# A change to a kernel

A Trainium2 kernel in Tile for eight cores. Each change is traced through the code before it is run; then its result is given, and at the end why.

## The inputs

From the reference program:

~~~python
kernel_name = 'mk_sandwich_d1_jaxref_r2_9a5a61'
~~~

The reference program's inputs, by name, type and shape, before any split over the cores:

~~~text
L0_attn_x: bfloat16 [2, 4096, 512]
L0_attn_w_qkv: bfloat16 [1536, 512]
L0_attn_w_proj: bfloat16 [512, 512]
L0_attn_b_proj: bfloat16 [512]
L0_ffn_Wq: bfloat16 [512, 512]
L0_ffn_Wk: bfloat16 [512, 512]
L0_ffn_Wv: bfloat16 [512, 512]
L0_ffn_Wqa: bfloat16 [512, 64]
L0_ffn_Wqb: bfloat16 [64, 512]
L0_ffn_Wka: bfloat16 [512, 64]
L0_ffn_Wkb: bfloat16 [64, 512]
L0_ffn_Wg1a: bfloat16 [512, 16]
L0_ffn_Wg1b: bfloat16 [16, 512]
L0_ffn_bg1: bfloat16 [512]
L0_ffn_Wg2a: bfloat16 [512, 16]
L0_ffn_Wg2b: bfloat16 [16, 512]
L0_ffn_bg2: bfloat16 [512]
L0_ffn_We: bfloat16 [512, 4]
L0_ffn_Wga: bfloat16 [512, 64]
L0_ffn_Wgb: bfloat16 [64, 512]
L0_ffn_norm_w: bfloat16 [64]
L0_ffn_Wo: bfloat16 [512, 512]
~~~

## The kernel

This version passes the check below.

~~~python
from concourse import mybir, bass
import concourse.tile as tile
from concourse.libnrt import get_dma_mask_from_physical, logical_to_physical_core_id
F = mybir.ActivationFunctionType
A = mybir.AluOpType
X = mybir.AxisListType
f32 = mybir.dt.float32
bf = mybir.dt.bfloat16
NCH = 8
P = 128
D = 512
GROUPS = [list(range(8))]
LN_EPS = 1e-5
ATT_EPS = 1.1920928955078125e-07
P_ATT = "L0_attn_"
P_FFN = "L0_ffn_"
def input_shard_spec():
    return {"L0_attn_x": ("core_a", ("core_b", "hbm"), None)}
def kernel(tc, ins, outs):
    nc = tc.nc
    v, s, g, pe, sy = nc.vector, nc.scalar, nc.gpsimd, nc.tensor, nc.sync
    out = outs[0]
    pid = nc.vector.partition_id()
    def order(prev, cur):
        if prev is not None:
            tc.add_manual_dep(
                cur.ins,
                prev.ins.name,
                mybir.DependencyInfo(mybir.DependencyClass.NoSync, mybir.DependencyReason.DATA),
                reason="psum group order",
            )
        return cur
    with tc.sbuf_pool(name="const", bufs=1) as cp, \
            tc.sbuf_pool(name="work", bufs=4) as wp, \
            tc.psum_pool(name="pmm", bufs=6) as pm, \
            tc.psum_pool(name="pacc", bufs=1) as pa:
        def mm(shape=(P, 512), dt=f32):
            return pm.tile(list(shape), dt, tag="mm", name="mm")
        def pipe(fn, n, lag=1, live=()):
            live, i, step = list(live), len(live), 0
            while live or i < n:
                if i < n and step % lag == 0:
                    live.append(fn(i))
                    i += 1
                step += 1
                keep = []
                for t in live:
                    try:
                        next(t)
                        keep.append(t)
                    except StopIteration:
                        pass
                live = keep
        def send_to(cc, sem, src_ap, dst_of, targets, acquire):
            for arm in tc.SwitchCoreId([mybir.EngineType.Pool], n=128):
                rank = arm.logical % 8
                def phys(r):
                    return logical_to_physical_core_id(arm.logical - rank + r) % 128
                for t in targets(rank):
                    cc.remote_dma(dst_of(rank), src_ap, remote_sem=sem, pid=phys(t) % 8, routing_id=arm.pa.rid,
                                  dma_engine_mask=get_dma_mask_from_physical(phys(rank), phys(t)))
                if not targets(rank):
                    cc.wait_entry_barrier(synchronizes=[])
                total = sum(bin(get_dma_mask_from_physical(phys(r), phys(rank))).count("1") for r in range(8) if rank in targets(r))
                if total:
                    cc.wait_inc(sem, total, acquire=acquire)
        early = tc.sbuf_pool(name="early", bufs=1)
        er = early.__enter__()
        xs = cp.tile([P, NCH, D], bf, name="xs")
        xv = ins["L0_attn_x"][0].rearrange("(c p) d -> p c d", p=P)
        wraw = er.tile([P, 16, D], bf, name="wraw")
        wqkv = ins["L0_attn_w_qkv"].rearrange("(o p) d -> p o d", p=P)
        def xload(i):
            sy.dma_start(out=xs[:, 2 * i:2 * i + 2, :], in_=xv[:, 2 * i:2 * i + 2, :])
        xload(0)
        sy.dma_start(out=wraw[:, 4:8, :], in_=wqkv[:, 4:8, :])
        sy.dma_start(out=wraw[:, 8:12, :], in_=wqkv[:, 8:12, :])
        for i in range(1, 4):
            xload(i)
        sy.dma_start(out=wraw[:, 0:4, :], in_=wqkv[:, 0:4, :])
        sy.dma_start(out=wraw[:, 12:16, :], in_=ins["L0_attn_w_proj"].rearrange("(o p) d -> p o d", p=P))
        def wload(name):
            t = cp.tile([P, 4, D], bf, name="w_" + name)
            sy.dma_start(out=t[:], in_=ins[P_FFN + name].rearrange("(k p) d -> p k d", p=P))
            return t
        wsm = cp.tile([P, 4, 260], bf, name="wsm")
        v.memset(wsm[:], 0.0)
        with nc.allow_non_contiguous_dma(reason="small weights"):
            for nm, c0, w in (("Wqa", 0, 64), ("Wka", 64, 64), ("Wga", 128, 64), ("Wg1a", 192, 16), ("Wg2a", 224, 16), ("We", 256, 4)):
                sy.dma_start(out=wsm[:, :, c0:c0 + w], in_=ins[P_FFN + nm].rearrange("(k p) d -> p k d", p=P))
        xT = cp.tile([P, 4, NCH * P], bf, name="xT")
        for c in range(2, NCH):
            sy.dma_start_transpose(out=xT[:, :, c * P:(c + 1) * P], in_=xs[:, c, :])
        wb = cp.tile([P, 5, D], bf, name="wb")
        v.memset(wb[:], 0.0)
        wbq, wbk, wbg, wbz1, wbz2 = [wb[:, i, :] for i in range(5)]
        sy.dma_start(out=wb[0:64, 0, :], in_=ins[P_FFN + "Wqb"][:])
        sy.dma_start(out=wb[64:128, 1, :], in_=ins[P_FFN + "Wkb"][:])
        sy.dma_start(out=wb[0:64, 2, :], in_=ins[P_FFN + "Wgb"][:])
        sy.dma_start(out=wb[64:80, 3, :], in_=ins[P_FFN + "Wg1b"][:])
        sy.dma_start(out=wb[80:81, 3, :], in_=ins[P_FFN + "bg1"][:].unsqueeze(0))
        sy.dma_start(out=wb[96:112, 4, :], in_=ins[P_FFN + "Wg2b"][:])
        sy.dma_start(out=wb[112:113, 4, :], in_=ins[P_FFN + "bg2"][:].unsqueeze(0))
        bpc = cp.tile([P, 4], bf, name="bpc")
        with nc.allow_non_contiguous_dma(reason="bias column"):
            sy.dma_start(out=bpc[:], in_=ins["L0_attn_b_proj"].rearrange("(k p) -> p k", p=P))
        bpr = cp.tile([1, D], bf, name="bpr")
        sy.dma_start(out=bpr[:], in_=ins["L0_attn_b_proj"][:].unsqueeze(0))
        nw = cp.tile([P, 1], bf, name="nw")
        sy.dma_start(out=nw[0:64, :], in_=ins[P_FFN + "norm_w"][:].unsqueeze(1))
        sy.dma_start(out=nw[64:128, :], in_=ins[P_FFN + "norm_w"][:].unsqueeze(1))
        wkv = cp.tile([P, 2, 4, D], bf, name="wkv")
        wq = wload("Wq")
        wo = wload("Wo")
        for i, nm in enumerate(("Wk", "Wv")):
            sy.dma_start(out=wkv[:, i], in_=ins[P_FFN + nm].rearrange("(k p) d -> p k d", p=P))
        ident = cp.tile([P, P], bf, name="ident")
        lmask = cp.tile([P, P], bf, name="lmask")
        tm = cp.tile([P, P], bf, name="tm")
        g.memset(ident[:], 1.0)
        g.affine_select(ident[:], ident[:], pattern=[[-1, P]], compare_op=A.is_equal, fill=0.0, base=0, channel_multiplier=1)
        g.memset(lmask[:], 1.0)
        g.affine_select(lmask[:], lmask[:], pattern=[[1, P]], compare_op=A.is_ge, fill=0.0, base=0, channel_multiplier=-1)
        g.memset(tm[:, 0:64], 1.0 / 16)
        g.affine_select(tm[:, 0:64], tm[:, 0:64], pattern=[[-1, 64]], compare_op=A.is_ge, fill=0.0, base=-1, channel_multiplier=1)
        g.memset(tm[64:128, 0:64], 0.0)
        g.memset(tm[:, 64:128], -1.0 / 16)
        g.affine_select(tm[:, 64:128], tm[:, 64:128], pattern=[[1, 64]], compare_op=A.is_ge, fill=0.0, base=64, channel_multiplier=-1)
        g.memset(tm[0:64, 64:128], 0.0)
        indh = cp.tile([P, 2], bf, name="indh")
        g.memset(indh[:], 0.0)
        g.memset(indh[0:64, 0:1], -1.0 / 16)
        g.memset(indh[64:128, 1:2], -1.0 / 16)
        bmask = cp.tile([P, 4], bf, name="bmask")
        g.memset(bmask[:], 0.0)
        for q in range(4):
            g.memset(bmask[32 * q:32 * q + 32, q:q + 1], 1.0)
        ones1 = cp.tile([1, P], bf, name="ones1")
        g.memset(ones1[:], 1.0)
        onesb = cp.tile([P, P], bf, name="onesb")
        v.memset(onesb[:], 1.0)
        selrow = cp.tile([P, P], bf, name="selrow")
        v.memset(selrow[:], 0.0)
        v.memset(selrow[0:1, 80:81], 1.0)
        v.memset(selrow[0:1, 112:113], 1.0)
        eps = cp.tile([P, 1], f32, name="eps")
        v.memset(eps[:], LN_EPS)
        hpow = cp.tile([P, 16], f32, name="hpow")
        v.memset(hpow[:, 0:8], -0.5)
        v.memset(hpow[:, 8:16], 0.5)
        def rsqrt(dst, var, n, scale=1.0, inv=None, pool=True):
            t = wp.tile([P, 8], f32, tag="rs_t", name="rs_t", bufs=8)
            if pool:
                v.tensor_scalar(t[:, 0:n], var, LN_EPS, None, op0=A.add)
                g.tensor_tensor(dst, t[:, 0:n], hpow[:, 0:n], op=A.pow)
                if inv is not None:
                    g.tensor_tensor(inv, t[:, 0:n], hpow[:, 8:8 + n], op=A.pow)
                return
            act(t[:, 0:n], var, F.Ln, bias=eps[:], scale=float(scale))
            act(dst, t[:, 0:n], F.Exp, scale=-0.5)
        def ln_stats(src, rs, pool=True):
            st = wp.tile([P, 6], f32, tag="ln_st", name="ln_st", bufs=8)
            mv = wp.tile([P, 2], f32, tag="ln_mv", name="ln_mv", bufs=8)
            v.bn_stats(st[:], src)
            v.bn_aggr(mv[:], st[:])
            rsqrt(rs, mv[:, 1:2], 1, pool=pool)
            return mv
        jk = er.tile([P, 4, D], bf, name="jk")
        wmean = er.tile([P, 12], f32, name="wmean")
        first = {}
        def centre(blk):
            for o in range(4):
                r = blk * 4 + o
                if blk == 0:
                    order(first["kk"], v.tensor_scalar(jk[:, o, :], wraw[:, r, :], 1.0 / D, 0.0, op0=A.mult, op1=A.add, accum_out=wmean[:, r:r + 1]))
                elif o < 3:
                    v.tensor_scalar(jk[:, o, :], wraw[:, r, :], 1.0 / D, 0.0, op0=A.mult, op1=A.add, accum_out=wmean[:, r:r + 1])
                else:
                    s.activation(jk[:, o, :], wraw[:, r, :], F.Copy, scale=1.0 / D, accum_out=wmean[:, r:r + 1])
            for o in range(4):
                r = blk * 4 + o
                v.tensor_scalar(wraw[:, r, :], wraw[:, r, :], wmean[:, r:r + 1], None, op0=A.subtract)
        wT = er.tile([P, 4, 2048], bf, name="wT")
        cnt = [0]
        def evac(o_, i_):
            cnt[0] += 1
            if cnt[0] % 2:
                s.copy(o_, i_)
            else:
                first["ev"] = v.tensor_copy(o_, i_)
        def wtrans(blk):
            for i in range(4):
                pt = mm((P, 512), bf)
                for o in range(4):
                    pe.transpose(pt[:, o * P:(o + 1) * P], wraw[:, blk * 4 + o, i * P:(i + 1) * P], ident[:])
                evac(wT[:, i, blk * 512:(blk + 1) * 512], pt[:])
        def transpose4(dst, src):
            pt = mm((P, 4, P), bf)
            for i in range(4):
                pe.transpose(pt[:, i, :], src[:, i * P:(i + 1) * P], ident[:])
            s.copy(dst, pt[:])
        cx0 = pa.tile([P, 2, 256], f32, tag="acc0", name="cx0")
        cx1 = pa.tile([P, 2, 256], f32, tag="acc1", name="cx1")
        cx = [cx0, cx1]
        vx_t = []
        for i in range(4):
            vx = er.tile([P, 4, 129], bf, name=f"vx{i}")
            g.memset(vx[:, :, 128:129], 1.0)
            vx_t.append(vx)
        sdA = cp.tile([P, NCH], f32, name="sdA")
        def x_stats(c):
            st = wp.tile([P, 6], f32, tag="ln_st", name="ln_st", bufs=8)
            mv = wp.tile([P, 2], f32, tag="ln_mv", name="ln_mv", bufs=8)
            rs = wp.tile([P, 1], f32, tag="ln_rs", name="ln_rs", bufs=8)
            order(first.get("ev"), v.bn_stats(st[:], xs[:, c, :]))
            v.bn_aggr(mv[:], st[:])
            rsqrt(rs[:], mv[:, 1:2], 1, inv=sdA[:, c:c + 1])
            return rs
        rs_first = []
        for c in range(2):
            transpose4(xT[:, :, c * P:(c + 1) * P], xs[:, c, :])
            rs_first.append(x_stats(c))
        for blk in (1, 2):
            centre(blk)
            wtrans(blk)
        prev = [None, None]
        lgA = cp.tile([P, NCH, 4], f32, name="lgA")
        def l1a(c):
            ts = slice(c * P, (c + 1) * P)
            if c > 1:
                rs = x_stats(c)
            else:
                rs = rs_first[c]
            if c == 3:
                centre(0)
                for o in range(4):
                    sy.dma_start_transpose(out=wT[:, :, o * P:(o + 1) * P], in_=wraw[:, o, :])
            yield
            yield
            kp = mm()
            for i in range(4):
                pe.matmul(kp[:], lhsT=xT[:, i, ts], rhs=wT[:, i, 512:1024], start=i == 0, stop=i == 3)
            kk = er.tile([P, D], bf, tag="kk", name="kk", bufs=4)
            kki = v.tensor_scalar(kk[:], kp[:], 0.0, rs[:], op0=A.max, op1=A.mult)
            first.setdefault("kk", kki)
            vp = mm()
            for i in range(4):
                pe.matmul(vp[:], lhsT=xT[:, i, ts], rhs=wT[:, i, 1024:1536], start=i == 0, stop=i == 3)
            vx = vx_t[c % 4]
            s.activation(vx[:, :, 0:128], vp[:].rearrange("p (a b) -> p a b", a=4), F.Copy, scale=rs[:])
            ep = mm((P, 4))
            for i in range(4):
                pe.matmul(ep[:], lhsT=xT[:, i, ts], rhs=wsm[:, i, 256:260], start=i == 0, stop=i == 3)
            v.tensor_copy(lgA[:, c, :], ep[:])
            yield
            for gi in range(4):
                m = pe.matmul(cx[gi // 2][:, gi % 2, 0:129], lhsT=kk[:, gi * P:(gi + 1) * P], rhs=vx[:, gi, :],
                              start=(c == 0 and gi % 2 == 0), stop=(c == NCH - 1), skip_group_check=True)
                prev[gi // 2] = order(prev[gi // 2], m)
            yield
        pipe(l1a, NCH, 1)
        w2p = mm((P, 7, 4))
        for cb in range(4):
            for ob_ in range(4):
                pe.matmul(w2p[:, cb, :], lhsT=wraw[:, 12 + ob_, cb * P:(cb + 1) * P], rhs=wsm[:, ob_, 256:260], start=ob_ == 0, stop=ob_ == 3)
        for i in range(4):
            pe.matmul(w2p[:, 4, :], lhsT=onesb[:], rhs=wsm[:, i, 256:260], start=i == 0, stop=i == 3)
        for i in range(4):
            pe.matmul(w2p[0:1, 5, :], lhsT=bpc[:, i:i + 1], rhs=wsm[:, i, 256:260], start=i == 0, stop=i == 3)
        w2f = cp.tile([P, 4, 4], f32, name="w2f")
        w2 = cp.tile([P, 4, 8], bf, name="w2")
        v.tensor_copy(w2f[:], w2p[:, 0:4, :])
        w2c = cp.tile([P, 4, 4], f32, name="w2c")
        swe = cp.tile([P, 4], f32, name="swe")
        v.tensor_copy(swe[:], w2p[:, 4, :])
        bwf = cp.tile([1, 4], f32, name="bwf")
        bw = cp.tile([1, 8], bf, name="bw")
        v.tensor_copy(bwf[:], w2p[0:1, 5, :])
        bwc = cp.tile([1, 4], f32, name="bwc")
        csend = cp.tile([P, 4, 33], bf, name="csend")
        for b in range(2):
            for q in range(4):
                v.tensor_copy(csend[32 * q:32 * q + 32, 2 * b:2 * b + 2, 0:32], cx[b][32 * q:32 * q + 32, :, 32 * q:32 * q + 32])
            v.tensor_copy(csend[:, 2 * b:2 * b + 2, 32:33], cx[b][:, :, 128:129])
        call = er.tile([P, 8, 132], bf, name="call")
        with tc.collective(replica_groups=GROUPS, shared_outs=[call[:]], sems=1) as cc:
            (recv,) = cc.sems
            inc = cc.remote_dma_broadcast_einops(call[:], csend[:].rearrange("p a b -> p (a b)"), remote_sem=recv, repeat="R p f -> S p R f")
            cc.wait_inc(recv, inc, acquire=[call[:]])
        nc.scalar.preload_act_table_set("softplus_and_others")
        qT = er.tile([P, 4, NCH * P], bf, name="qT")
        def qproj(h, gi):
            ts = slice(h * 512, (h + 1) * 512)
            qp = mm()
            for i in range(4):
                pe.matmul(qp[:], lhsT=wT[:, i, gi * P:(gi + 1) * P], rhs=xT[:, i, ts], start=i == 0, stop=i == 3)
            s.activation(qT[:, gi, ts], qp[:], F.Relu)
        wpm = er.tile([P, 4], f32, name="wpm")
        for i in range(4):
            pt = mm((P, 512), bf)
            for o in range(4):
                pe.transpose(pt[:, o * P:(o + 1) * P], wraw[:, 12 + o, i * P:(i + 1) * P], ident[:])
            s.activation(wT[:, i, 1536:2048], pt[:], F.Copy, accum_out=wpm[:, i:i + 1])
        s.activation(wpm[:], wpm[:], F.Copy, scale=-1.0 / D)
        for i in range(4):
            s.activation(wT[:, i, 1536:2048], wT[:, i, 1536:2048], F.Identity, bias=wpm[:, i:i + 1])
        bpm = er.tile([1, 1], f32, name="bpm")
        v.tensor_reduce(out=bpm[:], in_=bpr[:], op=A.add, axis=X.X)
        v.tensor_scalar(bpm[:], bpm[:], -1.0 / D, None, op0=A.mult)
        v.tensor_scalar(bpr[:], bpr[:], bpm[:], None, op0=A.add)
        for gi in range(4):
            qproj(0, gi)
        v.tensor_scalar(wq[:], wq[:], 0.125, None, op0=A.mult)
        v.tensor_scalar(wbq, wbq, 0.125, None, op0=A.mult)
        v.tensor_scalar(sdA[:], sdA[:], ATT_EPS, None, op0=A.mult)
        nwf = cp.tile([P, 1], f32, name="nwf")
        v.tensor_copy(nwf[:], nw[:])
        womean = er.tile([P, 4], f32, name="womean")
        for i in range(4):
            v.tensor_scalar(jk[:, i, :], wo[:, i, :], 1.0 / D, 0.0, op0=A.mult, op1=A.add, accum_out=womean[:, i:i + 1])
        for i in range(4):
            v.tensor_scalar(wo[:, i, :], wo[:, i, :], womean[:, i:i + 1], nwf[:], op0=A.subtract, op1=A.mult)
        with tc.high_priority():
            csum = cp.tile([P, 132], f32, name="csum")
            half = (pid // 4) * (4 * 132)
            v.tensor_reduce(out=csum[:], in_=call[:].rearrange("p r f -> p (r f)")[:, bass.ds(half, 528)].rearrange("p (r f) -> p f r", r=4), op=A.add, axis=X.X)
            bd = cp.tile([P, 4, 4, 33], bf, name="bd")
            for gi in range(4):
                v.tensor_tensor(bd[:, gi], csum[:].rearrange("p (a b) -> p a b", a=4)[:, gi:gi + 1, :].to_broadcast([P, 4, 33]),
                                bmask[:].unsqueeze(2).to_broadcast([P, 4, 33]), op=A.mult)
        g.tensor_tensor(w2c[:], wpm[:].unsqueeze(2).to_broadcast([P, 4, 4]), swe[:].unsqueeze(1).to_broadcast([P, 4, 4]), op=A.mult)
        g.tensor_tensor(w2f[:], w2f[:], w2c[:], op=A.add)
        g.tensor_copy(w2[:, :, 0:4], w2f[:])
        g.tensor_tensor(w2[:, :, 4:8], w2f[:], w2[:, :, 0:4], op=A.subtract)
        g.tensor_scalar(bwc[:], swe[0:1, :], bpm[:], None, op0=A.mult)
        g.tensor_tensor(bwf[:], bwf[:], bwc[:], op=A.add)
        g.tensor_copy(bw[:, 0:4], bwf[:])
        g.tensor_tensor(bw[:, 4:8], bwf[:], bw[:, 0:4], op=A.subtract)
        x1 = xs
        x3T = xT
        abs_ = cp.tile([P, 2, NCH * P], bf, name="abs")
        lgB = cp.tile([P, NCH, 8], f32, name="lgB")
        rs2 = cp.tile([P, NCH], f32, name="rs2")
        rs3 = cp.tile([P, NCH], f32, name="rs3")
        nbm = cp.tile([P, NCH], f32, name="nbm")
        sp1a = cp.tile([P, NCH, D], bf, name="sp1a")
        sp2a = cp.tile([P, NCH, D], bf, name="sp2a")
        sp1, sp2, tabl = [], [], []
        pre = None
        def act(*a_, **k_):
            return order(pre, s.activation(*a_, **k_))
        def l1b(c):
            ts = slice(c * P, (c + 1) * P)
            at = er.tile([P, D], bf, tag="at", name="at", bufs=4)
            for b in range(2):
                op = mm((P, 8, 33))
                for j in range(2):
                    gi = 2 * b + j
                    pe.matmul(op[:, 4 * j:4 * j + 4, :], lhsT=qT[:, gi, ts], rhs=bd[:, gi].rearrange("p a b -> p (a b)"), start=True, stop=True)
                z = wp.tile([P, 8], f32, tag="z", name="z")
                v.tensor_scalar(z[:], op[:, :, 32], sdA[:, c:c + 1], None, op0=A.add)
                v.reciprocal(z[:], z[:])
                v.tensor_tensor(at[:, b * 256:(b + 1) * 256].rearrange("p (a b) -> p a b", a=8), op[:, :, 0:32],
                                z[:].unsqueeze(2).to_broadcast([P, 8, 32]), op=A.mult)
            yield
            if c < 4:
                qproj(1, c)
            aT = er.tile([P, 4, P], bf, tag="aT", name="aT", bufs=8)
            transpose4(aT[:], at)
            yield
            yp = pa.tile([P, 512], f32, tag=f"acc{c % 2}", name="yp")
            pe.matmul(yp[:], lhsT=ones1[:], rhs=bpr[:], start=True, stop=False)
            for i in range(4):
                pe.matmul(yp[:], lhsT=aT[:, i, :], rhs=wT[:, i, 1536:2048], start=False, stop=i == 3)
            ssq = wp.tile([P, 1], f32, tag="ssq", name="ssq", bufs=8)
            sq2 = er.tile([P, D], bf, tag="yn", name="sq2", bufs=2)
            s.activation(sq2[:], yp[:], F.Square, accum_out=ssq[:])
            v.tensor_scalar(ssq[:], ssq[:], 1.0 / D, LN_EPS, op0=A.mult, op1=A.add)
            g.tensor_tensor(rs2[:, c:c + 1], ssq[:], hpow[:, 0:1], op=A.pow)
            yield
            v.scalar_tensor_tensor(x1[:, c, :], in0=yp[:], scalar=rs2[:, c:c + 1], in1=xs[:, c, :], op0=A.mult, op1=A.add)
            yield
            mv = ln_stats(x1[:, c, :], rs3[:, c:c + 1])
            v.tensor_scalar(nbm[:, c:c + 1], mv[:, 0:1], -1.0, None, op0=A.mult)
            xn = er.tile([P, D], bf, tag="kk", name="xn", bufs=4)
            v.tensor_scalar(xn[:], x1[:, c, :], mv[:, 0:1], rs3[:, c:c + 1], op0=A.subtract, op1=A.mult)
            yield
            transpose4(x3T[:, :, ts], xn)
            yield
            lp = mm((P, 264))
            pv = order(None, pe.matmul(lp[:, 256:264], lhsT=ones1[:], rhs=bw[:], start=True, stop=False, skip_group_check=True))
            for i in range(4):
                pv = order(pv, pe.matmul(lp[:, 256:264], lhsT=aT[:, i, :], rhs=w2[:, i, :], start=False, stop=i == 3, skip_group_check=True))
            for m_ in range(2):
                for i in range(4):
                    pv = order(pv, pe.matmul(lp[:, m_ * P:(m_ + 1) * P], lhsT=wsm[:, i, m_ * P:(m_ + 1) * P], rhs=x3T[:, i, ts], start=False, stop=(i == 3 and m_ == 0), skip_group_check=True))
            pv = order(pv, pe.matmul(lp[:, P:2 * P], lhsT=selrow[:], rhs=onesb[:], start=False, stop=True, skip_group_check=True))
            s.copy(abs_[:, :, ts], lp[:, 0:256].rearrange("p (a b) -> p a b", a=2))
            v.tensor_copy(lgB[:, c, :], lp[:, 256:264])
            yield
            for (lst, w_, nm) in ((sp1, wbz1, sp1a), (sp2, wbz2, sp2a)):
                zp = mm()
                pe.matmul(zp[:], lhsT=abs_[:, 1, ts], rhs=w_, start=True, stop=True)
                spt = nm[:, c, :]
                tabl.append(s.activation(spt, zp[:], F.Softplus, scale=-1.0))
                lst.append(spt)
            yield
        pipe(l1b, NCH, 1)
        abT = abs_[:, 0, :]
        smT = abs_[:, 1, :]
        early.__exit__(None, None, None)
        late = tc.sbuf_pool(name="late", bufs=1, reuse_waits="tile")
        dp = late.__enter__()
        ev0 = dp.tile([P, 8 * D], bf, name="ev0")
        g.memset(ev0[:, 0:3900], 0.0)
        g.memset(ev0[:, 0:3900].rearrange("p (a b) -> p a b", a=3)[:, :, 1280:1300], 1.0)
        f1 = tc.sbuf_pool(name="f1", bufs=1, reuse_waits="tile")
        fp = f1.__enter__()
        wk, wv = wkv[:, 0], wkv[:, 1]
        pre = nc.scalar.preload_act_table_set("natural_log_exp_and_others")
        for t in tabl:
            order(t, pre)
        lg = cp.tile([P, NCH, 4], f32, name="lg")
        v.tensor_tensor(lg[:], lgB[:, :, 0:4], lgB[:, :, 4:8], op=A.add)
        v.tensor_tensor(lg[:], lg[:], rs2[:].unsqueeze(2).to_broadcast([P, NCH, 4]), op=A.mult)
        v.tensor_tensor(lg[:], lg[:], lgA[:], op=A.add)
        lt_ = cp.tile([P, NCH, 4], f32, name="lt_")
        v.tensor_tensor(lt_[:], nbm[:].unsqueeze(2).to_broadcast([P, NCH, 4]), swe[:].unsqueeze(1).to_broadcast([P, NCH, 4]), op=A.mult)
        v.tensor_tensor(lg[:], lg[:], lt_[:], op=A.add)
        v.tensor_tensor(lg[:], lg[:], rs3[:].unsqueeze(2).to_broadcast([P, NCH, 4]), op=A.mult)
        lmx = cp.tile([P, NCH], f32, name="lmx")
        v.tensor_reduce(out=lmx[:], in_=lg[:], op=A.max, axis=X.X)
        oh = cp.tile([P, NCH, 4], f32, name="oh")
        v.tensor_tensor(oh[:], lg[:], lmx[:].unsqueeze(2).to_broadcast([P, NCH, 4]), op=A.is_equal)
        ld = cp.tile([P, NCH, 4], f32, name="ld")
        v.tensor_tensor(ld[:], lg[:], lmx[:].unsqueeze(2).to_broadcast([P, NCH, 4]), op=A.subtract)
        act(ld[:], ld[:], F.Exp)
        rw = cp.tile([P, NCH], f32, name="rw")
        v.tensor_reduce(out=rw[:], in_=ld[:], op=A.add, axis=X.X)
        v.reciprocal(rw[:], rw[:])
        ohb = cp.tile([P, NCH, 4], bf, name="ohb")
        v.tensor_copy(ohb[:], oh[:])
        rwoh = cp.tile([P, NCH, 4], bf, name="rwoh")
        v.tensor_tensor(rwoh[:], oh[:], rw[:].unsqueeze(2).to_broadcast([P, NCH, 4]), op=A.mult)
        ohh = cp.tile([P, NCH, 4, 2], bf, name="ohh")
        for h in range(2):
            v.tensor_scalar(ohh[:, :, :, h], oh[:], indh[:, h:h + 1], None, op0=A.mult)
        H = cp.tile([P, 20, 17], f32, name="H")
        v.memset(H[:, :, 16:17], 0.0)
        dd = cp.tile([P, 20, NCH], f32, name="dd")
        tme, m2 = [], []
        mkd = nc.dram_tensor("mkd", [1, NCH, 4, P], bf)
        S = dp.tile([P, NCH - 1, 1280], bf, name="S")
        send = cp.tile([P, 1300], bf, name="send")
        kg1T, kg2T, vs, last_exp = [], [], [], [None]
        def queries(ts):
            qp = mm((P, 4, P))
            pv = None
            for pr in range(4):
                for i in range(4):
                    pv = order(pv, pe.matmul(qp[:, pr, :], lhsT=wq[:, i, pr * P:(pr + 1) * P], rhs=x3T[:, i, ts], start=i == 0, stop=i == 3))
            return qp[:]
        kg2_i = {}
        EARLY = {(0, 2): [0], (1, 2): [1], (2, 2): [2], (6, 2): [3], (6, 3): [4], (7, 3): [5], (7, 4): [6]}
        def early_queries(c, seg):
            for e in EARLY.get((c, seg), []):
                es = slice(e * P, (e + 1) * P)
                s.copy(x3T[:, :, es], queries(es))
        def ph1(c):
            ts = slice(c * P, (c + 1) * P)
            kp = mm()
            for i in range(4):
                pe.matmul(kp[:], lhsT=x3T[:, i, ts], rhs=wk[:, i, :], start=i == 0, stop=i == 3)
            gm = mm()
            pe.matmul(gm[:], lhsT=tm[:], rhs=sp1[c], start=True, stop=True)
            eg = fp.tile([P, D], bf, tag="eg1", name="eg1", bufs=4)
            act(eg[:], gm[:], F.Exp, scale=-1.0)
            kg1 = fp.tile([P, D], bf, tag="kg1", name="kg1", bufs=8)
            v.tensor_tensor(kg1[:], kp[:], eg[:], op=A.mult)
            lp = mm((P, 8, 64))
            pe.matmul(lp[:], lhsT=abT[:, ts], rhs=wbk, start=True, stop=True)
            mx = wp.tile([P, 8], f32, tag="mx", name="mx")
            v.tensor_reduce(out=mx[:], in_=lp[:], op=A.max, axis=X.X)
            ls = fp.tile([P, 8, 64], f32, tag="ls", name="ls", bufs=4)
            s.copy(ls[:], lp[:])
            g.tensor_tensor(ls[:], ls[:], mx[:].unsqueeze(2).to_broadcast([P, 8, 64]), op=A.subtract)
            yield
            tp = mm((4, 2, P), bf)
            pe.transpose(tp[:, 0, :], ohb[:, c, :], ident[:])
            pe.transpose(tp[:, 1, :], rwoh[:, c, :], ident[:])
            oT = dp.tile([4, 2, P], bf, name=f"oT{c}")
            s.copy(oT[:], tp[:])
            sy.dma_start(out=mkd[0, c], in_=oT[:, 1, :])
            hp = mm((P, 20, 2))
            for pr in range(4):
                pe.matmul(hp[:, 4 * pr:4 * pr + 4, :], lhsT=sp2[c][:, pr * P:(pr + 1) * P], rhs=ohh[:, c].rearrange("p a b -> p (a b)"), start=True, stop=True)
                pe.matmul(hp[:, 16 + pr, :], lhsT=sp1[c][:, pr * P:(pr + 1) * P], rhs=indh[:], start=True, stop=True)
            v.tensor_copy(H[:, :, 2 * c:2 * c + 2], hp[:])
            Ep = mm((P, 2, P))
            pe.matmul(Ep[:], lhsT=oT[:, 0, :], rhs=oT[:].rearrange("p a b -> p (a b)"), start=True, stop=True)
            t = dp.tile([P, P], bf, tag="tme", name="tme", bufs=8)
            v.tensor_tensor(t[:], Ep[:, 0, :], tm[:], op=A.mult)
            tme.append(t)
            t = dp.tile([P, P], bf, tag="m2", name="m2", bufs=8)
            v.tensor_tensor(t[:], Ep[:, 1, :], lmask[:], op=A.mult)
            m2.append(t)
            vp = mm()
            for i in range(4):
                pe.matmul(vp[:], lhsT=x3T[:, i, ts], rhs=wv[:, i, :], start=i == 0, stop=i == 3)
            vt = dp.tile([P, D], bf, tag="vt", name="vt", bufs=8)
            s.copy(vt[:], vp[:])
            vs.append(vt)
            early_queries(c, 2)
            e1 = fp.tile([P, 8, 64], bf, tag="e1", name="e1", bufs=4)
            act(e1[:], ls[:], F.Exp)
            sm = wp.tile([P, 8], f32, tag="sm", name="sm", bufs=8)
            v.tensor_reduce(out=sm[:], in_=e1[:], op=A.add, axis=X.X)
            v.reciprocal(sm[:], sm[:])
            v.tensor_scalar(sm[:], sm[:], rw[:, c:c + 1], None, op0=A.mult)
            yield
            gm = mm()
            pe.matmul(gm[:], lhsT=tme[c][:], rhs=sp2[c], start=True, stop=True)
            eg = fp.tile([P, D], bf, tag="eg2", name="eg2", bufs=4)
            last_exp[0] = act(eg[:], gm[:], F.Exp, scale=-1.0)
            kg2u = fp.tile([P, 8, 64], bf, tag="kg2u", name="kg2u", bufs=4)
            v.tensor_tensor(kg2u[:], e1[:], eg[:].rearrange("p (a b) -> p a b", a=8), op=A.mult)
            kg2 = fp.tile([P, D], bf, tag="kg2", name="kg2", bufs=4)
            kg2_i[c] = g.tensor_tensor(kg2[:].rearrange("p (a b) -> p a b", a=8), kg2u[:], sm[:].unsqueeze(2).to_broadcast([P, 8, 64]), op=A.mult)
            t = dp.tile([P, 4, P], bf, tag="kg1T", name="kg1T", bufs=8)
            if c < 6:
                sy.dma_start_transpose(out=t[:], in_=kg1[:])
            else:
                transpose4(t[:], kg1)
            kg1T.append(t)
            early_queries(c, 3)
            vm = fp.tile([P, 8, 4, 64], bf, tag="vm", name="vm", bufs=3)
            v8 = vt[:].rearrange("p (a b) -> p a b", a=8)
            for e in range(2):
                v.tensor_scalar(vm[:, :, e, :], v8, oh[:, c, e:e + 1], None, op0=A.mult)
            act(vm[:, :, 2, :], v8, F.Copy, scale=oh[:, c, 2:3])
            g.tensor_tensor(vm[:, :, 3, :], v8, ohb[:, c, 3:4].unsqueeze(2).to_broadcast([P, 8, 64]), op=A.mult)
            yield
            t = dp.tile([P, 4, P], bf, tag="kg2T", name="kg2T", bufs=8)
            if c < 6:
                sy.dma_start_transpose(out=t[:], in_=kg2[:])
            else:
                transpose4(t[:], kg2)
            kg2T.append(t)
            w0 = pa.tile([P, 512], f32, tag="acc0", name="w0")
            w1 = pa.tile([P, 512], f32, tag="acc1", name="w1")
            wd = mm((P, 256))
            viaPE = c > 3
            if viaPE:
                pe.matmul(w0[:], lhsT=ident[:], rhs=S[:, c - 1, 0:512], start=True, stop=False, skip_group_check=True)
                pe.matmul(w1[:], lhsT=ident[:], rhs=S[:, c - 1, 512:1024], start=True, stop=False, skip_group_check=True)
                pe.matmul(wd[:], lhsT=ident[:], rhs=S[:, c - 1, 1024:1280], start=True, stop=False, skip_group_check=True)
            pw = None
            for h in range(8):
                pr, o = h // 2, 64 * (h % 2)
                w = (w0, w1)[pr // 2]
                pw = order(pw, pe.matmul(w[o:o + 64, (pr % 2) * 256:(pr % 2) * 256 + 256], lhsT=kg2[:, h * 64:h * 64 + 64],
                          rhs=vm[:, h].rearrange("p a b -> p (a b)"), start=(not viaPE and pr % 2 == 0), stop=True, skip_group_check=True))
                pw = order(pw, pe.matmul(wd[o:o + 64, pr * 64:pr * 64 + 64], lhsT=kg1[:, h * 64:h * 64 + 64],
                          rhs=vt[:, h * 64:h * 64 + 64], start=(not viaPE and pr == 0), stop=True, skip_group_check=True))
            dst = S[:, c, :] if c < NCH - 1 else send[:, 0:1280]
            v.tensor_tensor(dd[:, :, c], H[:, :, 2 * c + 1], H[:, :, 2 * c + 2], op=A.add)
            act(dd[:, :, c], dd[:, :, c], F.Exp)
            add = 0 < c <= 3
            if add:
                acc = fp.tile([P, 20, 64], f32, tag="sacc", name="sacc", bufs=2)
            for (w, a0, n) in ((w0, 0, 8), (w1, 8, 8), (wd, 16, 4)):
                if add:
                    v.tensor_tensor(acc[:, a0:a0 + n, :], w[:].rearrange("p (a b) -> p a b", b=64),
                                    S[:, c - 1, a0 * 64:(a0 + n) * 64].rearrange("p (a b) -> p a b", b=64), op=A.add)
                    continue
                v.tensor_tensor(dst[:, a0 * 64:(a0 + n) * 64].rearrange("p (a b) -> p a b", b=64),
                                w[:].rearrange("p (a b) -> p a b", b=64),
                                dd[:, a0:a0 + n, c:c + 1].to_broadcast([P, n, 64]), op=A.mult)
            early_queries(c, 4)
            if add:
                if c < 3:
                    yield
                order(kg2_i[c + 1] if c < 3 else None, (g if c < 3 else v).tensor_tensor(dst.rearrange("p (a b) -> p a b", b=64), acc[:], dd[:, :, c:c + 1].to_broadcast([P, 20, 64]), op=A.mult))
            yield
        pipe(ph1, NCH, 1)
        mkb = wkv[:].rearrange("p a b (c d) -> p (a b c) d", c=4).rearrange("p (c e) d -> p c e d", e=4)
        sy.dma_start(out=mkb, in_=mkd[:].to_broadcast([P, NCH, 4, P]))
        cum = cp.tile([P, 16, 20], f32, name="cum")
        v.tensor_reduce(out=cum[:, 15, :], in_=H[:], op=A.add, axis=X.X)
        act(send[:, 1280:1300], cum[:, 15, :], F.Exp)
        f1.__exit__(None, None, None)
        f2 = tc.sbuf_pool(name="f2", bufs=1, reuse_waits="tile")
        fp = f2.__enter__()
        evb = fp.tile([P, 2 * 8 * D], bf, name="evb")
        with tc.collective(replica_groups=GROUPS, shared_outs=[ev0[:]], sems=1) as cc:
            send_to(cc, cc.sems[0], send[:], lambda r: ev0[:, (r % 4) * 1300:(r % 4) * 1300 + 1300] if r % 4 < 3 else None,
                    lambda r: [r - r % 4 + t for t in (2, 3, 1) if t > r % 4], [ev0[:]])
        v.tensor_copy(cum[:, 0, :], H[:, :, 0])
        for i in range(1, 15):
            v.tensor_tensor(cum[:, i, :], cum[:, i - 1, :], H[:, :, i], op=A.add)
        pex = cp.tile([P, 15, 20], f32, name="pex")
        pexi = act(pex[:], cum[:, 0:15, :], F.Exp)
        Sin = dp.tile([P, 20, 64], bf, name="Sin")
        wgt = cp.tile([P, 20], f32, name="wgt")
        def incoming(after):
            with tc.high_priority():
                incoming_(after)
        def incoming_(after):
            def slot(i):
                return ev0[:, i * 1300:i * 1300 + 1280].rearrange("p (a b) -> p a b", b=64)
            def decay(i):
                return ev0[:, i * 1300 + 1280:i * 1300 + 1300]
            u = fp.tile([P, 20, 64], bf, tag="St", name="uS", bufs=3)
            order(after, v.tensor_tensor(wgt[:], decay(1), decay(2), op=A.mult))
            g.tensor_tensor(u[:], slot(1), decay(2).unsqueeze(2).to_broadcast([P, 20, 64]), op=A.mult)
            v.tensor_tensor(Sin[:], slot(0), wgt[:].unsqueeze(2).to_broadcast([P, 20, 64]), op=A.mult)
            v.tensor_tensor(Sin[:], Sin[:], slot(2), op=A.add)
            v.tensor_tensor(Sin[:], Sin[:], u[:], op=A.add)
        of = out.rearrange("b t d -> (b t) d").rearrange("(r c p) d -> c p r d", r=8, c=NCH, p=P)
        evd = nc.dram_tensor("evd", [8, P, D], bf)
        evd4 = nc.dram_tensor("evd4", [8, P, D], bf)
        evs = [evd[:], ev0[:]] + [evb[:, i * 8 * D:(i + 1) * 8 * D] for i in range(2)] + [evd4[:]]
        evs += [t[:].rearrange("p a b -> p (a b)") for t in (xT, sp1a, sp2a)]
        oc = []
        def open_round(j):
            outs_ = evs[0:5] if j == 0 else evs[5:]
            oc.append(tc.collective(replica_groups=GROUPS, shared_outs=outs_, sems=len(outs_), stream=f"out{j}"))
            oc.append(oc[-1].__enter__())
        def emit_piece(j):
            if j == 5:
                open_round(j)
            cc = oc[-1]
            sem = cc.sems[j if j < 5 else j - 5]
            if j in (0, 4):
                dst_of, whole = (lambda r: evs[j][r]), evs[j]
                landed, dst = evs[j][1:8], of[j].rearrange("p r d -> r p d")[1:8]
            else:
                dst_of, whole = (lambda r: evs[j][:, r * D:(r + 1) * D]), evs[j]
                landed, dst = evs[j].rearrange("p (r f) -> p r f", r=8)[:, 1:8, :], of[j][:, 1:8, :]
            send_to(cc, sem, xs[:, j, :], dst_of, lambda r: [0] if r else [], [whole])
            if j in (4, 7):
                oc[-2].__exit__(None, None, None)
            for arm in tc.SwitchCoreId([mybir.EngineType.SP], n=128):
                if arm.logical % 8 == 0:
                    sy.dma_start(out=of[j][:, 0, :], in_=xs[:, j, :])
                    sy.dma_start(out=dst, in_=landed)
        def ph2(c):
            ts = slice(c * P, (c + 1) * P)
            def entering():
                st = fp.tile([P, 20, 64], bf, tag="St", name="St", bufs=3)
                (g if c else v).tensor_tensor(st[:], Sin[:], pex[:, 2 * c, :].unsqueeze(2).to_broadcast([P, 20, 64]), op=A.mult)
                return st
            if c > 1:
                St = entering()
            qg = []
            for k, (spt, tmm) in enumerate(((sp1[c], tm), (sp2[c], tme[c]))):
                gT = mm((P, 4, P))
                for pr in range(4):
                    pe.matmul(gT[:, pr, :], lhsT=spt[:, pr * P:(pr + 1) * P], rhs=tmm[:], start=True, stop=True)
                eT = fp.tile([P, 4, P], bf, tag=f"eT{k}", name="eT", bufs=2)
                last_exp[0] = act(eT[:], gT[:], F.Exp)
                if k == 0:
                    qp = x3T[:, :, ts] if c < 7 else queries(ts)
                else:
                    qp = mm((P, 4, P))[:]
                    for pr in range(4):
                        pe.matmul(qp[:, pr, :], lhsT=wbq[:, pr * P:(pr + 1) * P], rhs=abT[:, ts], start=True, stop=True)
                t = fp.tile([P, 4, P], bf, tag=f"qg{k}", name="qg", bufs=3)
                v.tensor_tensor(t[:], qp, eT[:], op=A.mult)
                qg.append(t)
            yield
            qm = fp.tile([P, 4, 4, P], bf, tag="qm", name="qm", bufs=2)
            g.tensor_tensor(qm[:, 3], qg[1][:], mkb[:, c, 3:4, :].to_broadcast([P, 4, P]), op=A.mult)
            v.tensor_tensor(qm[:, 0:3], qg[1][:].unsqueeze(1).to_broadcast([P, 3, 4, P]), mkb[:, c, 0:3, :].unsqueeze(2).to_broadcast([P, 3, 4, P]), op=A.mult)
            am = [[None, None], [None, None]]
            for k, (kT, q_, msk) in enumerate(((kg1T[c], qg[0], lmask), (kg2T[c], qg[1], m2[c]))):
                aps = [mm((P, 4, P)), mm((P, 4, P))]
                for pr in range(4):
                    for par in range(2):
                        o = 64 * par
                        pe.matmul(aps[par][:, pr, :], lhsT=kT[o:o + 64, pr, :], rhs=q_[o:o + 64, pr, :], start=True, stop=True, tile_position=(o, 0))
                t = fp.tile([P, 2, 4, P], bf, tag=f"am{k}", name="am", bufs=2)
                src_ = fp.tile([P, 2, 4, P], bf, tag="amx", name="amx", bufs=2)
                for par in range(2):
                    s.copy(src_[:, par], aps[par][:])
                    am[k][par] = t[:, par]
                am_last = v.tensor_tensor(t[:].rearrange("p a b d -> p (a b) d"), src_[:].rearrange("p a b d -> p (a b) d"), msk[:].unsqueeze(1).to_broadcast([P, 8, P]), op=A.mult)
            if c == 0:
                incoming(am_last)
            if c <= 1:
                St = entering()
            yield
            Sl = S[:, c - 1, :].rearrange("p (a b) -> p a b", b=64) if c else None
            ss = wp.tile([P, 8], f32, tag="ss", name="ss")
            ops_ = [pa.tile([P, 4, 64], f32, tag=f"acc{par}", name="op") for par in range(2)]
            pv = None
            for pr in range(4):
                for e in range(5):
                    for par in range(2):
                        o = 64 * par
                        lt = qg[0][o:o + 64, pr, :] if e == 4 else qm[o:o + 64, e, pr, :]
                        rt = St[o:o + 64, 16 + pr, :] if e == 4 else St[o:o + 64, pr * 4 + e, :]
                        if c:
                            rl = Sl[o:o + 64, 16 + pr, :] if e == 4 else Sl[o:o + 64, pr * 4 + e, :]
                            pv = order(pv, pe.matmul(ops_[par][:, pr, :], lhsT=lt, rhs=rl, start=(pr == 0 and e == 0), stop=False, tile_position=(o, 0), skip_group_check=True))
                        pv = order(pv, pe.matmul(ops_[par][:, pr, :], lhsT=lt, rhs=rt, start=(not c and pr == 0 and e == 0), stop=False, tile_position=(o, 0), skip_group_check=True))
            for pr in range(4):
                for par in range(2):
                    h = 2 * pr + par
                    for k in range(2):
                        pv = order(pv, pe.matmul(ops_[par][:, pr, :], lhsT=am[k][par][:, pr, :], rhs=vs[c][:, h * 64:h * 64 + 64], start=False, stop=(pr == 3 and k == 1), skip_group_check=True))
            os_ = fp.tile([P, 4, 2, 64], bf, tag="os", name="os", bufs=2)
            for par in range(2):
                s.copy(os_[:, :, par, :], ops_[par][:])
            yield
            if c == 0:
                open_round(0)
            o8 = os_[:].rearrange("p a b d -> p (a b) d")
            sq = fp.tile([P, 8, 64], bf, tag="sq", name="sq", bufs=1)
            v.tensor_tensor(sq[:], o8, o8, op=A.mult)
            v.tensor_reduce(out=ss[:], in_=sq[:], op=A.add, axis=X.X)
            rr = wp.tile([P, 8], f32, tag="rr", name="rr")
            rsqrt(rr[:], ss[:], 8, scale=1.0 / 64, pool=False)
            ob = fp.tile([P, 8, 64], bf, tag="ob", name="ob", bufs=3)
            v.tensor_tensor(ob[:], o8, sg[c][:].rearrange("p (a d) -> p a d", a=8), op=A.mult)
            yield
            (g if c < NCH - 2 else v).tensor_tensor(ob[:], ob[:], rr[:].unsqueeze(2).to_broadcast([P, 8, 64]), op=A.mult)
            oTt = fp.tile([P, 4, P], bf, tag="aT", name="oTt", bufs=2)
            transpose4(oTt[:], ob[:].rearrange("p a d -> p (a d)"))
            yield
            yp = mm()
            for i in range(4):
                pe.matmul(yp[:], lhsT=oTt[:, i, :], rhs=wo[:, i, :], start=i == 0, stop=i == 3)
            rsF = wp.tile([P, 1], f32, tag="rsF", name="rsF")
            ssq = wp.tile([P, 1], f32, tag="ssq", name="ssq", bufs=8)
            sq2 = fp.tile([P, D], bf, tag="yn", name="sq2", bufs=1)
            act(sq2[:], yp[:], F.Square, accum_out=ssq[:])
            rsqrt(rsF[:], ssq[:], 1, scale=1.0 / D, pool=False)
            yield
            v.scalar_tensor_tensor(xs[:, c, :], in0=yp[:], scalar=rsF[:], in1=x1[:, c, :], op0=A.mult, op1=A.add)
            if c < 4:
                yield
            emit_piece(c)
            yield
        with tc.manual_schedule(engines={mybir.EngineType.Pool}):
            c0, c1 = ph2(0), ph2(1)
            next(c0)
            next(c1)
            next(c0)
            sg, tabl2 = [], []
            for c in range(NCH):
                ts = slice(c * P, (c + 1) * P)
                gp = mm()
                pe.matmul(gp[:], lhsT=smT[:, ts], rhs=wbg, start=True, stop=True)
                t = dp.tile([P, D], bf, tag="sg", name="sg", bufs=8)
                tabl2.append(order(pexi, order(last_exp[0], s.activation(t[:], gp[:], F.Silu))))
                sg.append(t)
            pre2 = nc.scalar.preload_act_table_set("natural_log_exp_and_others")
            for t in tabl2:
                order(t, pre2)
            pre = pre2
            pipe(ph2, NCH, 1, live=[c0, c1])
        f2.__exit__(None, None, None)
        late.__exit__(None, None, None)
~~~

## The check

Each version is built for the chip and then run in the instruction-level simulator with its race detector on. The run must end, and the outputs must be finite and agree with the reference within bounds. A version can fail by a data race, a semaphore race, a deadlock, NaN or inf, wrong values, a read of memory that it has not written, or a refusal by the build. The simulator fills memory that was never written with NaN and refuses most reads of bytes that still belong to an earlier tile. Tile gives a tile its slot at its first write; tiles of one tag take their slots in the order in which the code first writes them, while other ready work may be reordered; a deadlock over slots is found when the kernel is built.

## Change 1, to the kernel above

~~~diff
--- before.py
+++ after.py
@@ -363,7 +363,7 @@
                 v.tensor_tensor(at[:, b * 256:(b + 1) * 256].rearrange("p (a b) -> p a b", a=8), op[:, :, 0:32],
                                 z[:].unsqueeze(2).to_broadcast([P, 8, 32]), op=A.mult)
             yield
-            if c < 4:
+            if c < 2:
                 qproj(1, c)
             aT = er.tile([P, 4, P], bf, tag="aT", name="aT", bufs=8)
             transpose4(aT[:], at)
@@ -738,7 +738,7 @@
             rsqrt(rsF[:], ssq[:], 1, scale=1.0 / D, pool=False)
             yield
             v.scalar_tensor_tensor(xs[:, c, :], in0=yp[:], scalar=rsF[:], in1=x1[:, c, :], op0=A.mult, op1=A.add)
-            if c < 4:
+            if c < 2:
                 yield
             emit_piece(c)
             yield
~~~

### Trace

1. Hunk 1, in `l1b`: `if c < 4: qproj(1, c)` becomes `if c < 2`. It touches `qT[:, gi, 512:1024]` (pool `early`), one `mm` PSUM slot per call, four matmuls and one ScalarE Relu per call.
   Hunk 2, in `ph2`: the extra `yield` before `emit_piece(c)` now runs for c = 0, 1 only. It touches the trace order of `emit_piece`, hence of the `xs[:, c, :]` sends, the `cc.sems` waits and the Pool stream.

2. Writers of `qT`. The tile is made by `qT = er.tile([P, 4, NCH * P], bf, name="qT")`, shape [128, 4, 1024]. The only write is in `qproj(h, gi)`: `s.activation(qT[:, gi, ts], qp[:], F.Relu)` with `ts = slice(h * 512, (h + 1) * 512)`. The second argument is the head group gi, not a chunk.
   - `for gi in range(4): qproj(0, gi)` covers columns 0:512 for gi = 0, 1, 2, 3.
   - In `l1b`, before the change: c = 0..3 covers columns 512:1024 for gi = 0..3.
   - After the change: c = 0 covers gi 0 and c = 1 covers gi 1. Nothing covers `qT[:, 2, 512:1024]` or `qT[:, 3, 512:1024]`.

3. Readers of `qT`. `pe.matmul(op[:, 4 * j:4 * j + 4, :], lhsT=qT[:, gi, ts], ...)` with `gi = 2 * b + j` and `ts = slice(c * P, (c + 1) * P)`.
   - c = 0: columns 0:128, all four gi written by `qproj(0, gi)`.
   - c = 3: columns 384:512, also written.
   - c = 4, b = 0: gi 0 and 1 at columns 512:640. `qproj(1, 0)` and `qproj(1, 1)` are traced in the second segments of c = 0 and c = 1, pipe steps 1 and 2; c = 4 starts at step 4. Written in time.
   - c = 4, b = 1, j = 0: gi 2 at columns 512:640. No writer exists.
   - c = 7: gi 2 and 3 at columns 896:1024, the same gap.

4. Could those bytes hold finite data from something else? `qT` has its own tag by its name in `early`, `bufs=1`, and no other tile in the printed code shares that tag. `early` is opened after `const`, `work` and the PSUM pools and closes only after `pipe(l1b, NCH, 1)`; `late`, `f1` and `f2` come afterwards. So no earlier tile of this kernel owned the bytes, and the refusal of an earlier tile's bytes does not apply. They hold the simulator's NaN fill.

5. Following the value: TensorE multiplies the NaN `lhsT` by `bd[:, 2]`, so `op[:, 0:4, :]` for b = 1, c = 4 is NaN on every row. Zeros from `bmask` in `bd` do not remove it, since NaN times 0 is NaN. Then `z` takes `op[:, :, 32]`, its reciprocal is NaN, and `at[:, 256:512]` is NaN. `transpose4(aT[:], at)`, `yp`, `ssq`, `rs2[:, 4]` and `x1[:, 4, :]` follow. No max or select in this chain sits between the matmul and `x1` to hide it. The Relu is in `qproj`, upstream of the gap, and never runs for these bytes.

6. Does hunk 1 upset `mm` slots? Two fewer allocations of tag `mm` among six slots, each with its own evacuation removed along with it. No wait is left without its producer.

7. Hunk 2: does `emit_piece` stay in order? Without the extra yield the emission lies in segment 7, with it in segment 8. At pipe step t, c0 runs segment 3+t, c1 2+t, c2 1+t, c3 t, c4 t-1. Emissions: c0 at t = 5; c1 at t = 6; c2 at t = 6, after c1 in the `live` list; c3 at t = 7; c4 at t = 8; c7 at t = 11. The order 0..7 is kept, `open_round(0)` at c0's fourth segment (t = 1) still precedes all, and j = 5 still opens the second round before its use.

8. Operands of the moved emission: for c = 2, 3 the `scalar_tensor_tensor` that writes `xs[:, c, :]` is traced immediately before `emit_piece(c)`, as it already is for c = 4..7. Tile orders the send after it from the access history. The semaphore index `j if j < 5 else j - 5` is unchanged, and every core traces the same order. No fault is seen here.

9. Weighing: hunk 2 only moves two sends earlier. Hunk 1 leaves half of `qT`'s second half unwritten, on every schedule, and c = 4 reads it. Whether the report names the unwritten read or the non-finite value is the remaining doubt. SBUF bytes of a fresh tile are filled with NaN rather than refused, so the forecast is NaN surfacing at the c = 4 attention matmul and spreading to the outputs.

Verdict before the run: it produces NaN or inf (chance of passing: 2 in 100).

### Result

The version read memory that it had not written, or went out of bounds.

~~~text
concourse.bass_interp.WorkerFailure: Worker process crashed during simulation: 1 (exit code 1), 2 (exit code 1), 3 (exit code 1), 4 (exit code 1), 5 (exit code 1), 6 (exit code 1), 7 (exit code 1), 8 (exit code 1)
Worker 1 raised RuntimeError: Attempt to read data for sbuf tensor qT_607 (id: 85) accessed memory that's uninitialized
(The other workers' errors are in this exception's `raised`, and on stderr.)
~~~

## Trying a fix

Steps 2 to 4 found this fault: `qT_607` in the message is the tile `qT`, whose columns 512:1024 for gi 2 and 3 lost their writer with `if c < 2:` in `l1b`. A repair must supply all four groups before c = 4, within the two chunks kept.

~~~diff
--- before.py
+++ after.py
@@ -365,5 +365,6 @@
             yield
             if c < 2:
-                qproj(1, c)
+                qproj(1, 2 * c)
+                qproj(1, 2 * c + 1)
             aT = er.tile([P, 4, P], bf, tag="aT", name="aT", bufs=8)
             transpose4(aT[:], at)
~~~

c = 0 now writes groups 0 and 1, c = 1 groups 2 and 3, at pipe steps 1 and 2, before c = 4 first reads at step 4. Each call holds one of six `mm` slots until its own Relu frees it, and the total stays at four calls. The remaining risk is the earlier sends of pieces 2 and 3, which this run did not reach; their order 0 to 7 and their producers hold, so a pass is likely. Chance of passing: 90 in 100.

The patched version passed the check.

The run confirms the cure: all four head groups of the second token half are computed before chunk 4 reads them, and the message is gone; the patched version was not run on a chip. No order is added. What it gives up is part of the change's thinning: the calls are again four, two in each of two chunks. Restoring `c < 4` at this line would also mend it. The shorter `yield` condition passed together with the patch.

## Why change 1 failed

The rule comes from the message: a matmul's read of bytes never written, as here, stops the run. The code settles the rest. Before the change, `c` served as both chunk and head group, so the bound 4 matched the four groups that chunks 4 to 7 read through `lhsT=qT[:, gi, ts]`.

A chip would compute wrong values: for chunks 4 to 7, attention in head groups 2 and 3 would use whatever those bytes held, not the queries (not run).

The trace in hindsight. The forecast missed the reported outcome, though the cause was right: it expected NaN to surface, and the run stopped at the unwritten read. Steps 2 and 3 decided it.

False, step 9: "SBUF bytes of a fresh tile are filled with NaN rather than refused". The simulator refused the read as uninitialized, so the spread described in step 5 was never reached. Step 9 named the form of the report as its remaining doubt, and the message settles it.

Steps 7 and 8 recount correctly: emissions at t = 5, 6, 6, 7, 8, up to 11. The patched version keeps the shortened `yield` condition, so the check accepts that order.

To carry over. When a loop bound changes around a helper whose loop index selects a slice of a buffer, list the slices still written and compare them with every slice read later; in this simulator an unwritten SBUF slice read by a matmul, as here, stops the run at the read, before any NaN reaches an output.
